# A change to a kernel

A Trainium2 kernel in raw Bass. Each change is traced through the code before it is run; then its result is given, and at the end why.

## The inputs

From the reference program:

~~~python
kernel_name = 'mk_gnn_preln_d4_gnn_r8_7b6047'
~~~

The reference program's inputs, by name, type and shape:

~~~text
x: float32 [6250, 128]
src: int32 [200000]
dst: int32 [200000]
edge_attr_20: float32 [200000, 20]
edge_type_64: int32 [200000]
edge_weight1: float32 [200000, 1]
L0_gnn_W1: float32 [128, 128]
L0_gnn_b1: float32 [128]
L0_gnn_W2: float32 [128, 128]
L0_gnn_b2: float32 [128]
L1_gnn_W_in: float32 [128, 128]
L1_gnn_W_f1: float32 [20, 128]
L1_gnn_b_f1: float32 [128]
L1_gnn_W_f2: float32 [128, 128]
L1_gnn_b_f2: float32 [128]
L1_gnn_W_o1: float32 [128, 128]
L1_gnn_b_o1: float32 [128]
L1_gnn_W_o2: float32 [128, 128]
L1_gnn_b_o2: float32 [128]
L2_gnn_Wl: float32 [128, 128]
L2_gnn_bl: float32 [128]
L2_gnn_Wr: float32 [128, 128]
L2_gnn_br: float32 [128]
L2_gnn_We: float32 [1, 128]
L2_gnn_att: float32 [128]
L2_gnn_bias_out: float32 [128]
L2_gnn_bn_gamma: float32 [128]
L2_gnn_bn_beta: float32 [128]
L3_gnn_rel_embed_weight: float32 [64, 128]
L3_gnn_W: float32 [128, 128]
~~~

## The kernel

This version passes the check below. Parts that the changes do not touch are left out, as marked.

~~~python
from contextlib import ExitStack
import concourse.bass as bass
from concourse import mybir
F32 = mybir.dt.float32
BF16 = mybir.dt.bfloat16
I32 = mybir.dt.int32
ALU = mybir.AluOpType
ACT = mybir.ActivationFunctionType
AX = mybir.AxisListType.X
P = 128
NODES = 6250
D = 128
EDGES = 200000
# ... lines 14 to 16 left out
WIN = (NODES + P - 1) // P
# ... lines 18 to 20 left out
GE = KG * P
U = 4
NG = (EDGES // GE + 1 + WIN + U - 1) // U * U
# ... lines 24 to 37 left out
NL = NG + 2 * U
GP = NL // KG
class Since:
# ... lines 41 to 44 left out
    def passed(self, n, *sems):
        for sem in sems:
            self.counts[sem.name] = self(sem) + n
def flat(ap):
    return ap.rearrange("p a b -> p (a b)")
def program(nc, x, src, dst, attr, etype, weight, W1, b1, W2, b2, W_in, W_f1, b_f1, W_f2, b_f2,
            W_o1, b_o1, W_o2, b_o2, Wl, bl, Wr, br, We, att, bias_out, bn_g, bn_b, rel, WT3, out):
    since = Since()
# ... lines 53 to 61 left out
    with top:
# ... lines 63 to 139 left out
        k.nc, k.since, k.link, k.chain, k.linked, k.sem, k.sb, k.pb = nc, since, link, chain, linked, sem, sb, pb
# ... lines 141 to 157 left out
        k.stage = {n: sem(n) for n in (
            "staged", "turned", "turned_sb", "multiplied", "epilogued", "bulk_act", "bulk_pe",
            "rel_ready", "onehot_ready", "onehot_turned", "onehotT_ready", "summed", "added", "row_used",
            "attr_turned", "attrT_ready", "hidden_ready", "soft1", "soft2", "soft3", "soft4", "soft_ready",
            "filter_ready", "far_ready", "biased", "message_ready", "index_ready", "meta_ready",
            "edge_term", "in1", "in2", "in3", "product", "scores", "diagonal", "spread", "group_max",
            "new_max", "part1", "part2", "part3", "part4", "max_ready", "shrink_in", "shrink", "max_kept",
            "own_max", "below", "clipped", "expd", "prob_ready")}
# ... lines 166 to 204 left out
def pack_edges(k):
    nc, link, sem, sb = k.nc, k.link, k.sem, k.sb
    with ExitStack() as own:
# ... lines 208 to 211 left out
        at = sb(own, "at", [P, 2, JC * RBF])
# ... lines 213 to 290 left out
        for o in range(2):
# ... lines 292 to 323 left out
            k.since.passed(NCH, hot_ready, hot_used)
# ... lines 325 to 359 left out
                    link(dve, nc.vector.tensor_tensor(past[:, :, :], gi[:, :].unsqueeze(2).to_broadcast([GP, KG, WIN]),
                                                      upto[0:GP, 0:WIN].unsqueeze(1).to_broadcast([GP, KG, WIN]), ALU.is_ge))
                    link(dve, nc.vector.tensor_reduce(gw[o][:, :], past[:, :, :], AX, ALU.add))
                    link(dve, nc.vector.scalar_tensor_tensor(groups[:, 0:WIN], groups[:, 0:WIN], -float(GE),
                                                             count[o][:, 0:WIN], ALU.mult, ALU.add))
                    link(dve, nc.vector.tensor_tensor(took[:, :, :], past[:, :, :],
                                                      groups[0:GP, 0:WIN].unsqueeze(1).to_broadcast([GP, KG, WIN]), ALU.mult))
                    link(dve, nc.vector.tensor_reduce(gs[o][:, :], took[:, :, :], AX, ALU.add))
                    link(dve, nc.vector.scalar_tensor_tensor(gs[o][:, :], gi[:, :], float(GE), gs[o][:, :], ALU.mult, ALU.add))
                    link(dve, nc.vector.tensor_scalar(gs[o][:, :], gs[o][:, :], float(EDGES), None, ALU.min))
                    link(dve, nc.vector.tensor_copy(gs_i[o][:, :], gs[o][:, :]))
                    link(dve, nc.vector.tensor_copy(gw_i[o][:, :], gw[o][:, :]))
                    link(dve, nc.vector.tensor_scalar(gb[o][:, :], gw[o][:, :], float(P), None, ALU.mult))
                nc.vector.tensor_copy(run[:, :], first[1][:, :]).then_inc(listed, 1)
            @block.sync
            def _(sp):
                sp.wait_ge(listed, 1)
                for o in range(2):
                    for i, t in enumerate((gw_i[o], gs_i[o])):
                        sp.dma_start(k.lists[o, i, :].rearrange("(p q) -> p q", p=GP), t[:, :]).then_inc(list_out, 16)
                    sp.dma_start(k.bases[o, :].rearrange("(p q) -> p q", p=GP), gb[o][:, :]).then_inc(list_out, 16)
                sp.wait_ge(list_out, 96)
                for o in range(2):
                    sp.dma_start(k.glist[o][:, :, :], k.lists[o, :, :].rearrange("(a i) g -> a i g", a=1)).then_inc(list_in, 16)
                    sp.dma_start(k.gbase[o][:, :], k.bases[o:o + 1, :].broadcast_to([P, NL])).then_inc(list_in, 16)
                sp.wait_ge(list_in, 64)
        pos = sb(own, "pos", [P, J])
        pos_i = sb(own, "pos_i", [P, J], I32)
        place = sb(own, "place", [P, T, WP])
        ranked, placed, based, own_place = (sem(n) for n in ("ranked", "placed", "based", "own_place"))
        pos_ready, pos_out = sem("pos_ready"), sem("pos_out")
        with nc.Block() as block:
            @block.vector
# ... lines 393 to 401 stand in the diff
                    dve.wait_ge(placed, c + 1)
                    nc.vector.tensor_tensor(run[:, :], run[:, :], k.psum[1][:, 0:WP], ALU.add).then_inc(based, 1)
                    nc.vector.tensor_tensor(place[:, :, :], place[:, :, :], hot[:, 0, :, :], ALU.mult).then_inc(own_place, 1)
                    dve.wait_ge(own_place, 2 * c + 1)
                    nc.vector.tensor_reduce(pos[:, cols(c)], place[:, :, :], AX, ALU.add).then_inc(own_place, 1)
                    dve.wait_ge(own_place, 2 * c + 2)
                    one_hot(1, cols(c + 1), 0).then_inc(hot_ready, 1)
                dve.wait_ge(hot_ready, h0 + NCH + 1)
                nc.vector.tensor_copy(pos_i[:, :], pos[:, :]).then_inc(pos_ready, 1)
            @block.tensor
            def _(pe):
# ... lines 413 to 419 stand in the diff
                        n = T - 1 - t
                        nc.tensor.matmul(k.psum[0][:, (t + 1) * WP:T * WP].rearrange("p (t w) -> p t w", w=WP),
                                         k.ones_b[:, :], hot[:, 0, t:t + 1, :].to_broadcast([P, n, WP]),
                                         start=False, stop=t == T - 2)
                    for t in range(T):
                        last = nc.tensor.matmul(k.psum[1][:, 0:WP], k.ones_b[:, :], hot[:, 0, t, :],
                                                start=t == 0, stop=t == T - 1)
                    last.then_inc(ranked, 1)
            @block.sync
            def _(sp):
                sp.wait_ge(pos_ready, 1)
                sp.dma_start(k.epos.rearrange("(p j) a -> p (j a)", p=P), pos_i[:, :]).then_inc(pos_out, 16)
                sp.wait_ge(pos_out, 16)
        k.since.passed(NCH + 1, hot_ready)
def load_nodes(k):
    nc, link, xs = k.nc, k.link, k.xs
    zeroed, x_in = k.sem("zeroed"), k.sem("x_in")
    k.valid = k.sb(k.top, "valid", [P, 1])
    valid_i = k.sb(k.top, "valid_i", [P, 1], I32)
    with nc.Block() as block:
        @block.vector
        def _(dve):
            nc.vector.memset(xs[:, WIN - 1, :], 0.0).then_inc(zeroed, 1)
            dve.wait_ge(x_in, 1)
            link(dve, nc.vector.tensor_copy(k.valid[:, :], valid_i[:, :]))
            link(dve, nc.vector.tensor_scalar(k.valid[:, :], k.valid[:, :], float(LAST), None, ALU.is_lt))
            link(dve, nc.vector.memset(k.near[:, WIN, :], 0.0))
        @block.gpsimd
        def _(pool):
            pool.iota(valid_i[:, :], pattern=[[0, 1]], base=0, channel_multiplier=1).then_inc(x_in, 1)
        @block.sync
        def _(sp):
            sp.wait_ge(zeroed, 1)
# ... lines 453 to 456 left out
def layernorm_relu(k):
# ... lines 458 to 480 left out
    k.since.passed(2, by_act)
def split_near(k, t):
    nc = k.nc
    with nc.Block() as block:
        @block.vector
        def _(dve):
            parts = [k.near[:, 0:WIN, i * D:(i + 1) * D] for i in range(3)]
            split3(nc, lambda ins: k.link(dve, ins), *parts, t[:, :, :], k.acc[:, 0:WIN, 0:D])
def publish(k, t, split):
    nc = k.nc
    if split:
        split_near(k, t)
    out = k.stored
    b = k.since(out)
    with nc.Block() as block:
        @block.sync
        def _(sp):
            if split:
                sp.dma_start(k.table3.rearrange("(w p) c -> p w c", p=P), k.near[:, :, :]).then_inc(out, 16)
                sp.wait_ge(out, b + 16)
            else:
                sp.dma_start(k.table[0:WIN * P, :].rearrange("(w p) c -> p w c", p=P), t[:, :, :]).then_inc(out, 16)
                sp.dma_start(k.table[WIN * P:WP * P, :], k.ones[:, :]).then_inc(out, 16)
                sp.wait_ge(out, b + 32)
    k.since.passed(16 if split else 32, out)
TILES = 7
def node_product(k, W, bias, src, dst, how, add=None):
    assert WIN % TILES == 0
    nc, n = k.nc, TILES * D
    staged, turned, turned_sb, multiplied, epilogued = (k.stage[x] for x in ("staged", "turned", "turned_sb", "multiplied", "epilogued"))
    s, t, ts, m, e = (k.since(x) for x in (staged, turned, turned_sb, multiplied, epilogued))
    all_banks = k.banks[:, :, :].rearrange("p b c -> p (b c)")
    w_sb = k.weights[W][0]
    row = k.rows[bias][0] if bias else None
    turns = WIN // TILES
# ... lines 516 to 525 stand in the diff
                    nc.vector.tensor_tensor(st, src[:, win, 0:D], add[:, win, 0:D], ALU.add).then_inc(staged, 1)
                ps = all_banks[:, 1024:1024 + n].rearrange("p (w d) -> p w d", d=D)
                dve.wait_ge(multiplied, m + i + 1)
                if how == "relu":
                    nc.vector.tensor_scalar(dst[:, win, :], ps, 0.0, None, ALU.max).then_inc(epilogued, 2)
                elif how == "copy":
                    nc.vector.tensor_scalar(dst[:, win, :], ps, 1.0, None, ALU.mult).then_inc(epilogued, 2)
                elif how == "add":
# ... lines 534 to 544 stand in the diff
                pe.wait_ge(staged, s + i + 1)
                for w in range(TILES):
                    last = nc.tensor.transpose(all_banks[:, w * D:(w + 1) * D], k.staging[:, w * D:(w + 1) * D], k.ident[:, :])
                last.then_inc(turned, 1)
                pe.wait_ge(turned_sb, ts + i + 1)
                for w in range(TILES):
                    o = all_banks[:, 1024 + w * D:1024 + (w + 1) * D]
                    last = nc.tensor.matmul(o, k.staging_t[:, w * D:(w + 1) * D], w_sb[:, :], start=True, stop=row is None)
                    if row is not None:
                        last = nc.tensor.matmul(o, k.ones[0:1, :], row[:, :], start=False, stop=True)
                last.then_inc(multiplied, 1)
        @block.scalar
        def _(act):
            with act.Fori(0, turns) as i:
# ... lines 559 to 565 stand in the diff
    nc, link, hs = k.nc, k.link, k.hs
    soft = k.acc[:, 0:WIN, 0:D]
    by_act = k.stage["bulk_act"]
    b = k.since(by_act)
    with nc.Block() as block:
        @block.scalar
        def _(act):
            nc.scalar.activation(soft, hs[:, :, :], ACT.Abs).then_inc(by_act, 1)
            act.wait_ge(by_act, b + 1)
            nc.scalar.activation(soft, soft, ACT.Exp, scale=-1.0).then_inc(by_act, 1)
            act.wait_ge(by_act, b + 2)
            nc.scalar.activation(soft, soft, ACT.Ln, bias=1.0).then_inc(by_act, 1)
        @block.vector
        def _(dve):
            dve.wait_ge(by_act, b + 3)
            link(dve, nc.vector.tensor_scalar(hs[:, :, :], hs[:, :, :], 0.0, -LOG2, ALU.max, ALU.add))
            link(dve, nc.vector.tensor_tensor(hs[:, :, :], hs[:, :, :], soft, ALU.add))
    k.since.passed(3, by_act)
def skewed(eng, *stages):
    most = max(lead for lead, _ in stages)
    for n in range(-most, 0):
        for lead, stage in stages:
            if n + lead >= 0:
                stage(0, n + lead)
    with eng.Fori(0, NG, U) as g:
        for u in range(U):
            for lead, stage in stages:
                stage(g, u + lead)
def landed(g, ahead, each=16):
    return g * (each // U) + (ahead // U + 1) * each
def per_slot(since, sems, each, lead):
    for u, sem in enumerate(sems):
        since.passed(each * (NG // U + (u < lead)), sem)
def window(eng, k, o, g):
# ... lines 600 to 602 left out
def segment_sums(k, o):
    nc, st = k.nc, k.stage
    rel_ready, onehot_ready, summed, added = (st[x] for x in ("rel_ready", "onehot_ready", "summed", "added"))
    width, key = (RW, C_DST) if o == 0 else (MW, M_SRC)
    records = k.erec if o == 0 else k.mrec
    s_rel, s_hot, s_sum, s_add = (k.since(x) for x in (rel_ready, onehot_ready, summed, added))
    s_row, s_pool = [k.since(x) for x in k.rows_in], [k.since(x) for x in k.pool_done]
    lead = 1
    with ExitStack() as own:
# ... lines 612 to 615 left out
        with nc.Block() as block:
# ... lines 617 to 625 left out
            if o == 0:
                @block.gpsimd
                def _(pool):
                    def gather(g, a):
                        pool.wait_ge(k.rows_in[a], s_row[a] + landed(g, a))
                        pool.wait_ge(summed, s_sum + g + a + 1)
                        pool.sem_inc(k.begun, 1)
# ... lines 633 to 639 left out
            def _(dve):
                nc.vector.memset(k.acc[:, :, :], 0.0).then_inc(added, 2)
# ... lines 642 to 651 left out
                def add(g, a):
                    w = window(dve, k, o, g + a)
                    dve.wait_ge(summed, s_sum + U + g + a + 1)
                    dve.wait_ge(added, s_add + 2 + g + a)
                    nc.vector.tensor_tensor(k.acc[:, w, 0:D], k.psum[a % 2][:, 0:D].unsqueeze(1), k.acc[:, w, 0:D],
                                            ALU.add).then_inc(added, 1)
                skewed(dve, (lead, one_hot), (0, add))
            @block.tensor
            def _(pe):
                pe.sem_inc(summed, U)
                def total(g, a):
                    pe.wait_ge(onehot_ready, s_hot + g + a + 1)
                    pe.wait_ge(added, s_add + g + a + 1)
# ... lines 665 to 673 left out
    k.since.passed(NG + lead, rel_ready, onehot_ready)
    k.since.passed(NG + U, summed)
    k.since.passed(NG + 2, added)
# ... lines 677 to 679 left out
def filter_messages(k):
    nc, st = k.nc, k.stage
    names = ("rel_ready", "onehot_ready", "onehot_turned", "onehotT_ready", "attr_turned", "attrT_ready", "hidden_ready",
             "soft1", "soft2", "soft3", "soft4", "soft_ready", "filter_ready", "far_ready", "biased", "index_ready",
             "message_ready")
    (rel_ready, onehot_ready, onehot_turned, onehotT_ready, attr_turned, attrT_ready, hidden_ready, soft1, soft2, soft3,
     soft4, soft_ready, filter_ready, far_ready, biased, index_ready, message_ready) = (st[x] for x in names)
    at = {st[x].name: k.since(st[x]) for x in names}
# ... lines 688 to 690 left out
    with ExitStack() as own:
# ... lines 692 to 703 left out
        padded = k.sem("padded")
        with nc.Block() as block:
            @block.sync
            def _(sp):
                sp.wait_ge(padded, 2)
                sp.dma_start(k.mrec[EDGES:EP, :].rearrange("(p j) c -> p j c", j=8), pad[:, :, :]).then_inc(padded, 16)
                def load(g, a):
                    u = a % U
                    sp.wait_ge(message_ready, at[message_ready.name] + g + a + 1)
                    e0 = first_edge(sp, k, 0, g + a)
                    sp.dma_start(rows[:, u, :, :].rearrange("p q c -> p (q c)"),
                                 k.erec[bass.ds(e0, GE), :].rearrange("(p q) c -> p (q c)", q=KG)).then_inc(k.rows_in[u], 16)
                    sp.dma_start(pos[:, u, :], k.epos[bass.ds(e0, GE), :].rearrange("(p q) c -> p (q c)", q=KG))\
                        .then_inc(k.rows_in[u], 16)
                skewed(sp, (2, load))
                sp.wait_ge(padded, 18)
            @block.gpsimd
            def _(pool):
                def scatter(g, a):
                    pool.wait_ge(message_ready, at[message_ready.name] + U + g + a + 1)
                    pool.sem_inc(k.begun, 1)
                    for q in range(KG):
                        pool.indirect_dma_start(
                            k.mrec[:, :], bass.IndirectOffsetOnAxis(ap=index[:, a, q:q + 1], axis=0), msg[:, a, q, :], None,
                            bounds_check=EDGES - 1, oob_is_err=False).then_inc(k.pool_done[a], 16)
                skewed(pool, (0, scatter))
                for u in range(U):
                    pool.wait_ge(k.pool_done[u], s_pool[u] + 16 * KG * NG // U)
            @block.vector
            def _(dve):
                nc.vector.memset(pad[:, :, :], 0.0).then_inc(padded, 1)
                dve.wait_ge(padded, 1)
                nc.vector.memset(pad_i[:, :, M_SRC:M_SRC + 1], NOWHERE).then_inc(padded, 1)
# ... lines 737 to 742 stand in the diff
                    nc.vector.tensor_scalar(rel[:, u, :], rows[:, u, :, C_DST].bitcast(I32), k.gbase[0][:, bass.ds(g + a, 1)],
                                            None, ALU.subtract).then_inc(rel_ready, 1)
                    dve.wait_ge(rel_ready, at[rel_ready.name] + g + a + 1)
                    for q in range(KG):
                        last = nc.vector.tensor_scalar(hot[:, u, q, :], k.iota_b[:, :], rel[:, u, q:q + 1], None, ALU.is_equal)
                    last.then_inc(onehot_ready, 1)
                def softplus(g, a):
                    b = a % 2
                    dve.wait_ge(soft1, at[soft1.name] + g + a + 1)
                    nc.vector.tensor_scalar(sp_t[:, b, :], hidden_ps[b], k.bf1[:, :], 0.0, ALU.add, ALU.max).then_inc(soft4, 1)
                    dve.wait_ge(soft4, at[soft4.name] + g + a + 1)
                    dve.wait_ge(soft3, at[soft3.name] + g + a + 1)
                    nc.vector.scalar_tensor_tensor(sp_t[:, b, :], sp_t[:, b, :], -LOG2, soft[:, b, :], ALU.add, ALU.add)\
# ... lines 756 to 764 stand in the diff
                    dve.wait_ge(filter_ready, at[filter_ready.name] + g + a + 1)
                    dve.wait_ge(message_ready, at[message_ready.name] + U + g + a)
                    nc.vector.tensor_tensor(tmp[:, :, :], filter_ps[b].rearrange("p (q d) -> p q d", d=D),
                                            b_f2[:, :].unsqueeze(1).to_broadcast([P, KG, D]), ALU.add).then_inc(biased, 1)
                    dve.wait_ge(biased, at[biased.name] + g + a + 1)
                    dve.wait_ge(far_ready, at[far_ready.name] + g + a + 1)
                    for q in range(KG):
                        last = nc.vector.scalar_tensor_tensor(msg[:, u, q, 0:D], tmp[:, q, :], rows[:, u, q, C_WT:C_WT + 1],
                                                              far_ps[b][:, q * D:(q + 1) * D], ALU.mult, ALU.mult)
                    last.then_inc(message_ready, 1)
                skewed(dve, (2, one_hot), (1, softplus), (0, message))
            @block.scalar
            def _(act):
                act.sem_inc(onehotT_ready, 1)
                act.sem_inc(attrT_ready, 1)
                def turn(g, a):
                    u, b = a % U, a % 2
                    act.wait_ge(onehot_turned, at[onehot_turned.name] + g + a + 1)
                    nc.scalar.activation(hot_t[:, u, :], hot_ps, ACT.Copy).then_inc(onehotT_ready, 1)
                    act.wait_ge(attr_turned, at[attr_turned.name] + g + a + 1)
                    nc.scalar.activation(attr_t[:, b, :], attr_ps, ACT.Copy).then_inc(attrT_ready, 1)
                    act.wait_ge(hidden_ready, at[hidden_ready.name] + g + a + 1)
                    nc.scalar.activation(soft[:, b, :], hidden_ps[b], ACT.Abs, bias=k.bf1[:, :]).then_inc(soft1, 1)
                    act.wait_ge(soft1, at[soft1.name] + g + a + 1)
                    nc.scalar.activation(soft[:, b, :], soft[:, b, :], ACT.Exp, scale=-1.0).then_inc(soft2, 1)
                    act.wait_ge(soft2, at[soft2.name] + g + a + 1)
                    nc.scalar.activation(soft[:, b, :], soft[:, b, :], ACT.Ln, bias=1.0).then_inc(soft3, 1)
                skewed(act, (2, turn))
            @block.tensor
            def _(pe):
                def turn(g, a):
                    u = a % U
                    pe.wait_ge(onehot_ready, at[onehot_ready.name] + g + a + 1)
                    pe.wait_ge(onehotT_ready, at[onehotT_ready.name] + g + a + 1)
                    for q in range(KG):
                        last = nc.tensor.transpose(hot_ps[:, q * P:(q + 1) * P], hot[:, u, q, :], k.ident_b[:, :])
                    last.then_inc(onehot_turned, 1)
                    pe.wait_ge(attrT_ready, at[attrT_ready.name] + g + a + 1)
                    for q in range(KG):
                        last = nc.tensor.transpose(attr_ps[:, q * P:(q + 1) * P], rows[:, u, q, 0:RBF], k.ident[:, :])
                    last.then_inc(attr_turned, 1)
                def filters(g, a):
                    b = a % 2
                    pe.wait_ge(soft_ready, at[soft_ready.name] + 2 + g + a + 1)
                    pe.wait_ge(message_ready, at[message_ready.name] + U - 1 + g + a)
                    for q in range(KG):
                        last = nc.tensor.matmul(filter_ps[b][:, q * D:(q + 1) * D], sp_t[:, b, q * P:(q + 1) * P], w_f2[:, :],
                                                start=True, stop=True)
                    last.then_inc(filter_ready, 1)
                    near_rows(pe, k, 0, g + a, far_ps[b], hot_t[:, a % U, :], onehotT_ready, at[onehotT_ready.name] + 1 + g + a + 1)\
                        .then_inc(far_ready, 1)
                def hidden(g, a):
                    b = a % 2
                    pe.wait_ge(attrT_ready, at[attrT_ready.name] + 1 + g + a + 1)
                    pe.wait_ge(soft_ready, at[soft_ready.name] + g + a + 1)
                    nc.tensor.matmul(hidden_ps[b], k.w_f1[:, :], attr_t[:, b, :], start=True, stop=True).then_inc(hidden_ready, 1)
                skewed(pe, (2, turn), (1, filters), (2, hidden))
    since = k.since
    since.passed(NG + 2, rel_ready, onehot_ready, onehot_turned, attr_turned, hidden_ready, soft1, soft2, soft3)
# ... lines 824 to 830 stand in the diff
def near_rows(pe, k, o, g, ps, hot_t, ready, value, stop=True):
    nc = k.nc
    w = window(pe, k, o, g)
    pe.wait_ge(ready, value)
    for q in range(KG):
        for part in range(3):
            last = nc.tensor.matmul(ps[:, q * D:(q + 1) * D], hot_t[:, q * P:(q + 1) * P], k.near[:, w, part * D:(part + 1) * D]
                                    .rearrange("p a d -> p (a d)"), start=part == 0, stop=stop and part == 2)
    return last
def attention(k, layer):
    nc, st, o = k.nc, k.stage, layer
    names = ("rel_ready", "onehot_ready", "onehot_turned", "onehotT_ready", "edge_term", "far_ready", "in1", "in2", "in3",
             "product", "scores", "diagonal", "spread", "group_max", "new_max", "shrink_in", "part1", "part2", "part3", "part4",
             "max_ready", "max_kept", "shrink", "own_max", "below", "clipped", "expd", "prob_ready", "summed", "added")
    (rel_ready, onehot_ready, onehot_turned, onehotT_ready, edge_term, near_ready, in1, in2, in3, product, scores, diagonal,
     spread, group_max, new_max, shrink_in, part1, part2, part3, part4, max_ready, max_kept, shrink, own_max, below, clipped,
     expd, prob_ready, summed, added) = (st[x] for x in names)
    base = {st[x].name: k.since(st[x]) for x in names}
    s_row, s_pool = [k.since(x) for x in k.rows_in], [k.since(x) for x in k.pool_done]
    at = lambda sem, n: base[sem.name] + n
    width, key, other = (RW, C_DST, C_SRC) if o == 0 else (MW, M_SRC, M_DST)
    records = k.erec if o == 0 else k.mrec
    HW = P if o == 0 else P + NTYPE
    We, att = k.wide["We"][0], k.wide["att"][0]
    XW = D + 4
    with ExitStack() as own:
        sb = lambda name, shape, dt=F32: k.sb(own, f"{name}{o}", shape, dt)
        rows, rel = sb("a_rows", [P, U, KG, width]), sb("a_rel", [P, U, KG])
        kind = sb("a_kind", [P, U, KG])
        hot, hot_t = sb("a_hot", [P, 2, KG, HW], BF16), sb("a_hot_t", [P, U, GE], BF16)
        not_t = sb("a_not_t", [P, U, GE], BF16)
        kind_t = sb("a_kind_t", [NTYPE, 2, GE], BF16) if o else None
        far = sb("a_far", [P, U, KG, XW])
# ... lines 864 to 866 left out
        gmax, nmax = sb("a_gmax", [P, 1]), sb("a_nmax", [P, 1])
        rest, parts = sb("a_rest", [P, 2]), sb("a_parts", [P, 2, 4], BF16)
        fall, factor = sb("a_fall", [P, 2]), sb("a_factor", [P, 2])
        under, ex = sb("a_under", [P, 2, KG]), sb("a_ex", [P, 2, KG])
        prob = sb("a_prob", [P, 2, KG, P])
        hot_ps = k.psum[0].bitcast(BF16)
        near_ps, spread_ps, own_ps, sum_ps = k.psum[1:3], k.psum[3], k.psum[4], k.psum[5:7]
        with nc.Block() as block:
            @block.sync
            def _(sp):
                def load(g, a):
                    sp.wait_ge(summed, at(summed, g + a + 1))
                    e0 = first_edge(sp, k, o, g + a)
                    sp.dma_start(rows[:, a % U, :, :].rearrange("p q c -> p (q c)"),
                                 records[bass.ds(e0, GE), :].rearrange("(p q) c -> p (q c)", q=KG)).then_inc(k.rows_in[a % U], 16)
                skewed(sp, (3, load))
            @block.gpsimd
            def _(pool):
                def gather(g, a):
                    u = a % U
                    pool.wait_ge(k.rows_in[u], s_row[u] + landed(g, a))
                    pool.wait_ge(summed, at(summed, g + a + 1))
                    pool.sem_inc(k.begun, 1)
                    for q in range(KG):
                        pool.indirect_dma_start(
                            far[:, u, q, 0:D], None, k.table[:, :],
                            bass.IndirectOffsetOnAxis(ap=rows[:, u, q, other:other + 1].bitcast(I32), axis=0))\
                            .then_inc(k.pool_done[u], 16)
                skewed(pool, (2, gather))
            @block.vector
            def _(dve):
                nc.vector.memset(k.acc[:, :, :], 0.0)
                nc.vector.memset(far[:, :, :, :], 1.0)
# ... lines 900 to 905 stand in the diff
                    u, b = a % U, a % 2
                    dve.wait_ge(k.rows_in[u], s_row[u] + landed(g, a))
                    nc.vector.tensor_scalar(rel[:, u, :], rows[:, u, :, key].bitcast(I32), k.gbase[o][:, bass.ds(g + a, 1)],
                                            None, ALU.subtract).then_inc(rel_ready, 1)
                    if o:
                        nc.vector.tensor_copy(kind[:, u, :], rows[:, u, :, M_TYPE].bitcast(I32)).then_inc(rel_ready, 1)
                    dve.wait_ge(rel_ready, at(rel_ready, (1 + o) * (g + a + 1)))
                    dve.wait_ge(onehot_turned, at(onehot_turned, g + a + 1))
                    for q in range(KG):
                        last = nc.vector.tensor_scalar(hot[:, b, q, 0:P], k.iota_b[:, :], rel[:, u, q:q + 1], None, ALU.is_equal)
                        if o:
                            last = nc.vector.tensor_scalar(hot[:, b, q, P:HW], k.iota_b[:, 0:NTYPE], kind[:, u, q:q + 1], None,
                                                           ALU.is_equal)
                    last.then_inc(onehot_ready, 1)
# ... lines 920 to 926 stand in the diff
                        nc.vector.tensor_tensor(work[:, :, :], near_ps[b].rearrange("p (q d) -> p q d", d=D), far[:, u, :, 0:D],
                                                ALU.add).then_inc(in1, 1)
                        dve.wait_ge(in1, at(in1, g + a + 1))
                        dve.wait_ge(edge_term, at(edge_term, g + a + 1))
                        nc.vector.tensor_tensor(work[:, :, :], work[:, :, :], term[:, b, :, :], ALU.add).then_inc(in2, 1)
                        dve.wait_ge(in2, at(in2, g + a + 1))
                        nc.vector.scalar_tensor_tensor(work[:, :, :], work[:, :, :], 0.2, work[:, :, :], ALU.mult, ALU.max)\
                            .then_inc(in3, 1)
                        dve.wait_ge(in3, at(in3, g + a + 1))
                        nc.vector.tensor_tensor(work[:, :, :], work[:, :, :], att[:, :].unsqueeze(1).to_broadcast([P, KG, D]),
                                                ALU.mult).then_inc(product, 1)
                    else:
                        dve.wait_ge(edge_term, at(edge_term, g + a + 1))
                        nc.vector.tensor_tensor(work[:, :, :], term[:, b, :, :], far[:, u, :, 0:D], ALU.mult).then_inc(product, 1)
                    dve.wait_ge(product, at(product, g + a + 1))
                    nc.vector.tensor_reduce(score[:, u, :], work[:, :, :], AX, ALU.add).then_inc(scores, 1)
                def node_max(g, a):
# ... lines 944 to 950 stand in the diff
                    dve.wait_ge(new_max, at(new_max, n + 1))
                    nc.vector.tensor_tensor(fall[:, b:b + 1], k.top_score[:, w], nmax[:, :], ALU.subtract).then_inc(shrink_in, 1)
                    nc.vector.tensor_copy(parts[:, b, 0:1], nmax[:, :]).then_inc(part1, 1)
                    dve.wait_ge(part1, at(part1, n + 1))
                    nc.vector.tensor_tensor(rest[:, 0:1], nmax[:, :], parts[:, b, 0:1], ALU.subtract).then_inc(part2, 1)
                    dve.wait_ge(part2, at(part2, n + 1))
                    nc.vector.tensor_copy(parts[:, b, 1:2], rest[:, 0:1]).then_inc(part3, 1)
                    dve.wait_ge(part3, at(part3, n + 1))
                    nc.vector.tensor_tensor(parts[:, b, 2:3], rest[:, 0:1], parts[:, b, 1:2], ALU.subtract).then_inc(max_ready, 1)
                    nc.vector.tensor_scalar(k.top_score[:, w], nmax[:, :], 1.0, None, ALU.mult).then_inc(max_kept, 1)
                def under_max(g, a):
                    u, b, n = a % U, a % 2, g + a
                    dve.wait_ge(own_max, at(own_max, n + 1))
                    dve.wait_ge(scores, at(scores, 2 + n + 1))
                    nc.vector.scalar_tensor_tensor(under[:, b, :], own_ps[:, 0:KG], -1.0, score[:, u, :], ALU.mult, ALU.add)\
                        .then_inc(below, 1)
                    dve.wait_ge(below, at(below, 1 + n + 1))
                    nc.vector.tensor_scalar(under[:, b, :], under[:, b, :], 0.0, None, ALU.min).then_inc(clipped, 1)
                def probabilities(g, a):
                    u, b, n = a % U, a % 2, g + a
                    dve.wait_ge(expd, at(expd, n + 1))
                    for q in range(KG):
                        last = nc.vector.tensor_scalar(prob[:, b, q, :], k.iota_b[:, :], rel[:, u, q:q + 1], ex[:, b, q:q + 1],
                                                       ALU.is_equal, ALU.mult)
                    last.then_inc(prob_ready, 1)
                def add(g, a):
                    b, n = a % 2, g + a
                    w = window(dve, k, o, n)
                    dve.wait_ge(summed, at(summed, U + n + 1))
                    dve.wait_ge(shrink, at(shrink, n + 1))
                    dve.wait_ge(added, at(added, 2 + n))
                    nc.vector.scalar_tensor_tensor(k.acc[:, w, 0:D + 1], k.acc[:, w, 0:D + 1], factor[:, b:b + 1],
                                                   sum_ps[b][:, 0:D + 1].unsqueeze(1), ALU.mult, ALU.add).then_inc(added, 1)
                skewed(dve, (0, under_max), (3, one_hot), (0, probabilities), (1, node_max), (2, score_edges), (0, add))
            @block.scalar
            def _(act):
                act.sem_inc(onehotT_ready, 1)
# ... lines 988 to 1008 left out
                def shrinks(g, a):
                    b, n = a % 2, g + a
                    act.wait_ge(shrink_in, at(shrink_in, n + 1))
                    nc.scalar.activation(factor[:, b:b + 1], fall[:, b:b + 1], ACT.Exp).then_inc(shrink, 1)
                def diagonals(g, a):
# ... lines 1014 to 1017 left out
                    last.then_inc(diagonal, 1)
                skewed(act, (0, exps), (3, turn), (1, shrinks), (2, diagonals))
            @block.tensor
            def _(pe):
                pe.sem_inc(onehot_turned, 2)
                def spreads(g, a):
                    u, b, n = a % U, a % 2, g + a
                    pe.wait_ge(diagonal, at(diagonal, n + 1))
                    pe.wait_ge(group_max, at(group_max, n + 1))
                    nc.tensor.matmul(spread_ps, k.ones[:, :], diag[:, b, :, :].rearrange("p q n -> p (q n)"), start=True, stop=False)
                    nc.tensor.matmul(spread_ps, k.floor_b[:, :], not_t[:, u, :], start=False, stop=True).then_inc(spread, 1)
# ... lines 1029 to 1038 left out
                def sums(g, a):
                    u, b, n = a % U, a % 2, g + a
                    pe.wait_ge(prob_ready, at(prob_ready, n + 1))
                    pe.wait_ge(added, at(added, n + 1))
                    for q in range(KG):
                        last = nc.tensor.matmul(sum_ps[b][:, 0:D + 1], prob[:, b, q, :], far[:, u, q, 0:D + 1],
                                                start=q == 0, stop=q == KG - 1)
                    last.then_inc(summed, 1)
                def rows_near(g, a):
                    u, b, n = a % U, a % 2, g + a
                    pe.wait_ge(scores, at(scores, n + 1))
                    if o == 0:
                        near_rows(pe, k, o, n, near_ps[b], hot_t[:, u, :], onehotT_ready, at(onehotT_ready, 1 + n + 1))\
                            .then_inc(near_ready, 1)
                        return
                    w = window(pe, k, o, n)
                    pe.wait_ge(onehotT_ready, at(onehotT_ready, 1 + n + 1))
                    for q in range(KG):
                        cols = slice(q * P, (q + 1) * P)
                        for part in range(3):
                            nc.tensor.matmul(near_ps[b][:, cols], hot_t[:, u, cols], k.near[:, w, part * D:(part + 1) * D]
                                             .rearrange("p a d -> p (a d)"), start=part == 0, stop=False)
                        for part in range(3):
                            last = nc.tensor.matmul(near_ps[b][:, cols], kind_t[:, b, cols], k.rel3[:, part * D:(part + 1) * D],
                                                    start=False, stop=part == 2)
                    last.then_inc(near_ready, 1)
                def own_maxima(g, a):
                    u, b, n = a % U, a % 2, g + a
                    pe.wait_ge(max_ready, at(max_ready, n + 1))
                    pe.wait_ge(below, at(below, n + 1))
                    for q in range(KG):
                        for part in range(3):
                            last = nc.tensor.matmul(own_ps[:, q:q + 1], hot_t[:, u, q * P:(q + 1) * P], parts[:, b, part:part + 1],
                                                    start=part == 0, stop=part == 2)
                    last.then_inc(own_max, 1)
                skewed(pe, (1, spreads), (3, turn), (0, sums), (3, rows_near), (1, own_maxima))
    since = k.since
    since.passed((NG + 3) * (1 + o), rel_ready)
    since.passed(NG + 3, onehot_ready, near_ready, edge_term)
    since.passed(NG + 5, onehot_turned)
# ... lines 1079 to 1086 stand in the diff
    per_slot(since, k.pool_done, 16 * KG, 2)
def gat_output(k):
    nc, link, hs, acc, stat = k.nc, k.link, k.hs, k.acc, k.stat
    by_act, by_pe = k.stage["bulk_act"], k.stage["bulk_pe"]
    b, p = k.since(by_act), k.since(by_pe)
    full = [P, WIN, D]
    spread = lambda t: t.unsqueeze(1).to_broadcast(full)
    with ExitStack() as own:
        part, mean = k.sb(own, "bn_part", [P, D]), k.sb(own, "bn_mean", [P, D])
        scale = k.sb(own, "bn_scale", [P, D])
        with nc.Block() as block:
            @block.vector
            def _(dve):
                link(dve, nc.vector.tensor_scalar(stat[0][:, :], acc[:, 0:WIN, D], 1e-16, None, ALU.add))
                link(dve, nc.vector.reciprocal(stat[0][:, :], stat[0][:, :]))
                link(dve, nc.vector.tensor_tensor(acc[:, 0:WIN, 0:D], acc[:, 0:WIN, 0:D], stat[0][:, :].unsqueeze(2).to_broadcast(full), ALU.mult))
                link(dve, nc.vector.tensor_tensor(hs[:, :, :], hs[:, :, :], acc[:, 0:WIN, 0:D], ALU.add))
                nc.vector.tensor_tensor(hs[:, :, :], hs[:, :, :], spread(k.wide["bias_out"][0][:, :]), ALU.add).then_inc(by_act, 1)
                dve.wait_ge(by_act, b + 2)
                for i, t in enumerate((hs[:, :, :], acc[:, 0:WIN, 0:D])):
                    if i:
                        link(dve, nc.vector.tensor_tensor(t, hs[:, :, :], hs[:, :, :], ALU.mult))
                    link(dve, nc.vector.tensor_scalar(t[:, WIN - 1, :], t[:, WIN - 1, :], k.valid[:, :], None, ALU.mult))
                    nc.vector.tensor_reduce(part[:, :], t.rearrange("p w d -> p d w"), AX, ALU.add).then_inc(by_pe, 1)
                    dve.wait_ge(by_pe, p + 2 * i + 2)
                    if i == 0:
                        link(dve, nc.vector.tensor_scalar(mean[:, :], k.psum[0][:, 0:D], 1.0 / NODES, None, ALU.mult))
                        link(dve, nc.vector.tensor_tensor(hs[:, :, :], hs[:, :, :], spread(mean[:, :]), ALU.subtract))
                    else:
                        nc.vector.tensor_scalar(scale[:, :], k.psum[0][:, 0:D], 1.0 / NODES, 1e-5, ALU.mult, ALU.add).then_inc(by_act, 1)
                dve.wait_ge(by_act, b + 4)
                link(dve, nc.vector.reciprocal(scale[:, :], scale[:, :]))
                link(dve, nc.vector.tensor_tensor(scale[:, :], scale[:, :], k.wide["bn_g"][0][:, :], ALU.mult))
                link(dve, nc.vector.tensor_tensor(hs[:, :, :], hs[:, :, :], spread(scale[:, :]), ALU.mult))
                link(dve, nc.vector.tensor_tensor(hs[:, :, :], hs[:, :, :], spread(k.wide["bn_b"][0][:, :]), ALU.add))
# ... lines 1122 to 1133 left out
    k.since.passed(4, by_act, by_pe)
def relation_output(k):
# ... lines 1136 to 1168 left out
    k.since.passed(2, by_act)
    k.since.passed(4, by_pe)
def store_nodes(k):
# ... lines 1172 to 1179 left out
    k.since.passed(32, out)
# ... lines 1181 to 1199 left out
~~~

## The check

Each version is built for the chip and then run in the instruction-level simulator with its race detector on. The run must end, and the outputs must be finite and agree with the reference within bounds. A version can fail by a data race, a semaphore race, a deadlock, NaN or inf, wrong values, a read of memory that it has not written, or a refusal by the build. The simulator fills memory that was never written with NaN and refuses most reads of bytes that still belong to an earlier tile.

## Change 1, to the kernel above

~~~diff
--- before.py
+++ after.py
@@ -393,9 +393,10 @@
             def _(dve):
                 h0 = k.since(hot_ready)
                 one_hot(1, cols(0), 0).then_inc(hot_ready, 1)
+                dve.sem_inc(based, 1)
                 with dve.Fori(0, NCH) as c:
                     dve.wait_ge(ranked, c + 1)
-                    dve.wait_ge(based, c)
+                    dve.wait_ge(based, c + 1)
                     dve.wait_ge(hot_ready, h0 + c + 1)
                     nc.vector.tensor_tensor(place[:, :, :], k.psum[0][:, 0:T * WP].rearrange("p (t w) -> p t w", w=WP),
                                             run[:, :].unsqueeze(1).to_broadcast([P, T, WP]), ALU.add).then_inc(placed, 1)
@@ -413,7 +414,7 @@
                 h0 = k.since(hot_ready)
                 with pe.Fori(0, NCH) as c:
                     pe.wait_ge(hot_ready, h0 + c + 1)
-                    pe.wait_ge(based, c)
+                    pe.wait_ge(based, c + 1)
                     f = hot[:, 0, :, :].rearrange("p t w -> p (t w)")
                     nc.tensor.matmul(k.psum[0][:, 0:T * WP], k.before_b[:, :], f, start=True, stop=False)
                     for t in range(T - 1):
@@ -516,10 +517,11 @@
     with nc.Block() as block:
         @block.vector
         def _(dve):
+            dve.sem_inc(epilogued, 1)
             with dve.Fori(0, turns) as i:
                 win = bass.ds(i * TILES, TILES)
                 st = k.staging[:, :].rearrange("p (w d) -> p w d", d=D)
-                dve.wait_ge(epilogued, e + i * 2)
+                dve.wait_ge(epilogued, e + 1 + i * 2)
                 if add is None:
                     nc.vector.tensor_scalar(st, src[:, win, 0:D], 1.0, None, ALU.mult).then_inc(staged, 1)
                 else:
@@ -534,11 +536,11 @@
                     nc.vector.tensor_tensor(dst[:, win, :], ps, dst[:, win, :], ALU.add).then_inc(epilogued, 2)
                 else:
                     nc.vector.tensor_scalar(st, ps, 0.2, None, ALU.mult).then_inc(epilogued, 1)
-                    dve.wait_ge(epilogued, e + i * 2 + 1)
+                    dve.wait_ge(epilogued, e + i * 2 + 2)
                     nc.vector.tensor_tensor(st, st, ps, ALU.max).then_inc(k.stage["bulk_pe"], 1)
                     dve.wait_ge(k.stage["bulk_pe"], k.since(k.stage["bulk_pe"]) + i + 1)
                     nc.vector.tensor_tensor(dst[:, win, :], st, dst[:, win, :], ALU.add).then_inc(epilogued, 1)
-            dve.wait_ge(epilogued, e + 2 * turns)
+            dve.wait_ge(epilogued, e + 1 + 2 * turns)
         @block.tensor
         def _(pe):
             with pe.Fori(0, turns) as i:
@@ -559,7 +561,7 @@
                 act.wait_ge(turned, t + i + 1)
                 nc.scalar.activation(k.staging_t[:, :], all_banks[:, 0:n], ACT.Copy).then_inc(turned_sb, 1)
     k.since.passed(turns, staged, turned, turned_sb, multiplied)
-    k.since.passed(2 * turns, epilogued)
+    k.since.passed(2 * turns + 1, epilogued)
     if how == "leaky":
         k.since.passed(turns, k.stage["bulk_pe"])
 def shifted_softplus(k):
@@ -737,6 +739,7 @@
                 nc.vector.memset(msg[:, :, :, :], 0.0).then_inc(message_ready, U)
                 dve.wait_ge(message_ready, at[message_ready.name] + U)
                 dve.sem_inc(soft_ready, 2)
+                dve.sem_inc(index_ready, 1)
                 def one_hot(g, a):
                     u = a % U
                     dve.wait_ge(k.rows_in[u], s_row[u] + landed(g, a, 32))
@@ -756,9 +759,9 @@
                         .then_inc(soft_ready, 1)
                 def message(g, a):
                     u, b = a % U, a % 2
-                    dve.wait_ge(index_ready, at[index_ready.name] + 2 * (g + a))
+                    dve.wait_ge(index_ready, at[index_ready.name] + 1 + 2 * (g + a))
                     nc.vector.tensor_scalar(off[:, :], rel[:, u, :], float(P), FAR, ALU.is_ge, ALU.mult).then_inc(index_ready, 1)
-                    dve.wait_ge(index_ready, at[index_ready.name] + 2 * (g + a) + 1)
+                    dve.wait_ge(index_ready, at[index_ready.name] + 2 * (g + a) + 2)
                     dve.wait_ge(k.pool_done[u], s_pool[u] + landed(g, a, 16 * KG) - 16 * KG)
                     nc.vector.tensor_tensor(index[:, u, :], off[:, :], pos[:, u, :], ALU.add).then_inc(index_ready, 1)
                     nc.vector.tensor_copy(msg[:, u, :, M_SRC:M_SRC + 3].bitcast(I32), rows[:, u, :, C_SRC:C_SRC + 3].bitcast(I32))
@@ -824,7 +827,7 @@
     since.passed(NG + 3, onehotT_ready, attrT_ready, soft_ready)
     since.passed(NG + 1, soft4, filter_ready, far_ready)
     since.passed(NG, biased)
-    since.passed(2 * NG, index_ready)
+    since.passed(2 * NG + 1, index_ready)
     since.passed(NG + U, message_ready)
     per_slot(since, k.rows_in, 32, 2)
     per_slot(since, k.pool_done, 16 * KG, 0)
@@ -900,6 +903,7 @@
                 nc.vector.memset(k.top_score[:, :], -BIG).then_inc(added, 2)
                 dve.wait_ge(added, at(added, 2))
                 dve.sem_inc(summed, U)
+                dve.sem_inc(max_kept, 1)
                 for s, c in ((scores, 2), (group_max, 1), (below, 1)):
                     dve.sem_inc(s, c)
                 def one_hot(g, a):
@@ -920,7 +924,6 @@
                 def score_edges(g, a):
                     u, b = a % U, a % 2
                     dve.wait_ge(k.pool_done[u], s_pool[u] + landed(g, a, 16 * KG))
-                    dve.wait_ge(product, at(product, g + a))
                     dve.wait_ge(scores, at(scores, 2 + g + a))
                     if o == 0:
                         dve.wait_ge(near_ready, at(near_ready, g + a + 1))
@@ -944,7 +947,7 @@
                     b, n = a % 2, g + a
                     w = window(dve, k, o, n)
                     dve.wait_ge(spread, at(spread, n + 1))
-                    dve.wait_ge(max_kept, at(max_kept, n))
+                    dve.wait_ge(max_kept, at(max_kept, 1 + n))
                     nc.vector.tensor_reduce(gmax[:, :], spread_ps, AX, ALU.max).then_inc(group_max, 1)
                     dve.wait_ge(group_max, at(group_max, 1 + n + 1))
                     nc.vector.tensor_tensor(nmax[:, :], gmax[:, :], k.top_score[:, w], ALU.max).then_inc(new_max, 1)
@@ -1079,8 +1082,9 @@
     since.passed(NG + 4, onehotT_ready, scores)
     if o == 0:
         since.passed(NG + 2, in1, in2, in3)
-    since.passed(NG + 2, product, diagonal, group_max, added)
-    since.passed(NG + 1, spread, new_max, shrink_in, part1, part2, part3, max_ready, max_kept, shrink, own_max, below)
+    since.passed(NG + 2, product, diagonal, group_max, added, max_kept)
+    since.passed(NG + 1, spread, new_max, shrink_in, part1, part2, part3, max_ready, shrink, own_max, below)
+    since.passed(1, below)
     since.passed(NG, clipped, expd, prob_ready)
     since.passed(NG + U, summed)
     per_slot(since, k.rows_in, 16, 3)
~~~

### Trace

**Step 1. The diff, hunk by hunk.**
- pack_edges, DVE: a `dve.sem_inc(based, 1)` is added and the `based` wait goes from `c` to `c + 1`. This concerns `run`, `place` and banks 0 and 1.
- pack_edges, PE: the `based` wait goes from `c` to `c + 1`.
- node_product, DVE: `sem_inc(epilogued, 1)` is added and the waits become `e + 1 + i * 2`, `e + i * 2 + 2` and `e + 1 + 2 * turns`. This concerns `staging`.
- node_product, count: `2 * turns + 1` for `epilogued`.
- filter_messages: `sem_inc(index_ready, 1)` is added, with both waits one higher. This concerns `off` and `index`.
- filter_messages, count: `2 * NG + 1` for `index_ready`.
- attention, DVE: `sem_inc(max_kept, 1)` is added.
- attention, score_edges: the first wait on `product` is removed. This concerns `work`.
- attention, node_max: the wait becomes `at(max_kept, 1 + n)`. This concerns `gmax` and `nmax`.
- attention, counts: `max_kept` moves to the `NG + 2` line, `below` stays on the `NG + 1` line, and `since.passed(1, below)` is new.

**Step 2. `based`.** Can PE or DVE start a trip early?
- At c=0 both wait for 1, which `sem_inc` supplies. The first `tensor_tensor(run, ...).then_inc(based, 1)` makes it 2.
- At c=1 both wait for 2, so the update of `run` from trip 0 is complete. At the last trip, c=NCH-1, the wait is NCH, made of 1 plus NCH-1 updates.
- Could the update of trip 0 stand in for the `sem_inc`? It comes after `dve.wait_ge(ranked, 1)`, which needs PE past its own wait, so it cannot.
- The semaphore is created in pack_edges by `sem(n)`, and no base is used. The meaning equals the old one.

**Step 3. `epilogued`.** Take how="relu", with WIN=49, TILES=7 and turns=7.
- The value starts at e and `sem_inc` makes it e+1. Trip 0 waits for e+1. Its epilogue adds 2, giving e+3, and trip 1 waits for e+3.
- Trip 6 waits for e+13, and the final wait is e+15 = e+1+14. The count passes on 15.
- For the leaky case, trip 0 starts at e+1, the first instruction gives e+2, and the wait is `e + i * 2 + 2` = e+2. The last instruction gives e+3. Trip 3 waits for e+7, then e+8, and ends at e+9.
- The printed PE loop waits on `staged` and `turned_sb`, and ACT on `turned`. Neither uses `epilogued`, so no unshifted reader remains there.

**Step 4. `index_ready`.** Let b be the base.
- n=0: the value is b+1 and the wait is b+1. Writing `off` gives b+2, met by the wait `2 * 0 + 2`. Writing `index` gives b+3.
- n=1: the wait is b+3, so `index` of trip 0 has finished reading `off` before `off` is overwritten.
- n=NG-1: the wait is b+2NG-1 and the end value is b+2NG+1, which matches the count. The scatter on Pool waits on `message_ready`, not on this semaphore.

**Step 5. The removed `product` wait.** Does anything still order the new write of `work` after the last product write and its reader?
- The remaining wait is `dve.wait_ge(scores, at(scores, 2 + g + a))`. With 2 seeded, n=1 needs 3, so `tensor_reduce` of trip 0 has completed.
- That reduce was issued after `dve.wait_ge(product, at(product, 1))`, so the product of trip 0 was complete as well.
- At n=0 the old wait asked only for the base. For n=200 the scores wait of 202 implies product 200. The removed wait was therefore implied, and `work` stays protected.
- The increments of `product` are unchanged: NG+2 of them, from lead 2.

**Step 6. `max_kept`.** node_max has lead 1, so it runs NG+1 times.
- n=0 waits for base+1, from `sem_inc`. The `top_score` write gives base+2, and n=1 waits for base+2.
- The end value is base + 1 + (NG+1) = base + NG + 2, which matches the new line. Lines 988 to 1008, 1014 to 1017 and 1029 to 1038 are left out, and no claim is made on them.

**Step 7. `below`.** It stays on the `NG + 1` line and gets another 1. Which total is real?
- The increments are `(below, 1)` in the seeding loop, giving 1, and `.then_inc(below, 1)` in `under_max`.
- The stage is `(0, under_max)`. In `skewed`, the prologue runs a stage only if n + lead >= 0 for n < 0, which is never true for lead 0. It therefore runs NG times.
- The real total is NG+1. The diff adds no increment of `below`.
- `passed` does `self.counts[sem.name] = self(sem) + n`, so the two calls accumulate to NG+2. The recorded count is one above the hardware value after the first attention.

**Step 8. Does a later user read that base?**
- `base = {st[x].name: k.since(st[x]) for x in names}` includes "below", and `k.stage` is shared. The function serves both layers: `o == 0` selects `k.erec`, otherwise `k.mrec` with types and `rel3`. The call lines are left out, but the o=1 branches and `relation_output` show that a second layer exists.
- The first attention has the same base as before. PE `own_maxima(0)` waits for base+1, which the seed meets. DVE waits for base+2 after the first `under_max`. It runs to its end.
- In the second attention, let B be the recorded base; the real value is B-1. The seed makes it B.
- PE `own_maxima(0)` executes `pe.wait_ge(below, at(below, n + 1))`, which is B+1. The value is B, so PE stops before `last.then_inc(own_max, 1)`.
- The only further increment is in DVE `under_max(0)`, behind `dve.wait_ge(own_max, at(own_max, 1))`. That needs the very matmul PE is holding back.
- Each waits for the other. Even past that point, DVE's wait on B+2 would see only B+1. No other printed line increments `below`.

**Step 9. Weighing.** The seeded shifts of steps 2, 3, 4 and 6 balance, and the removed wait is implied by `scores`. The extra `since.passed(1, below)` is harmless in the first attention and certain on every schedule in the second: PE on `below` and DVE on `own_max` block each other. No race or wrong value is met earlier in the printed lines. The forecast is a deadlock in the second attention layer.

Verdict before the run: it deadlocks (chance of passing: 3 in 100).

### Result

The version deadlocked.

~~~text
DeadlockException: Deadlock detected!
simulate(): machine quiescent with 30 timeline(s) still parked — deadlock:
  core 0 I-5152: parked on SemWait { wait: SyncWait { sync_type: semaphore, id: 177, ant_name: Some("rows_in0"), wait_mode: sem_ge_reg, wait_value: None, wait_reg: Some("Pool_tmp_5148") }, receive_overhead_ns: 8 }
  core 0 I-5287: parked on SemWait { wait: SyncWait { sync_type: semaphore, id: 172, ant_name: Some("own_max"), wait_mode: sem_ge_reg, wait_value: None, wait_reg: Some("DVE_tmp_5283") }, receive_overhead_ns: 11 }
  core 0 I-5755: parked on SemWait { wait: SyncWait { sync_type: semaphore, id: 174, ant_name: Some("clipped"), wait_mode: sem_ge_reg, wait_value: None, wait_reg: Some("Activation_tmp_5752") }, receive_overhead_ns: 8 }
  core 0 I-6054: parked on SemWait { wait: SyncWait { sync_type: semaphore, id: 173, ant_name: Some("below"), wait_mode: sem_ge_imm, wait_value: Some(443), wait_reg: None }, receive_overhead_ns: 29 }
[cut]
~~~

## Trying a fix

Steps 7 and 8 found this fault: the new `since.passed(1, below)` records one increment of `below` that no engine makes. In the message, I-6054 is parked on `below` for 443 and I-5287 on `own_max`, the two mutual waits that step 8 names. The message is cut after four timelines.

~~~diff
--- before.py
+++ after.py
@@ -1085,5 +1085,4 @@
     since.passed(NG + 2, product, diagonal, group_max, added, max_kept)
     since.passed(NG + 1, spread, new_max, shrink_in, part1, part2, part3, max_ready, shrink, own_max, below)
-    since.passed(1, below)
     since.passed(NG, clipped, expd, prob_ready)
     since.passed(NG + U, summed)
~~~

Without the line, `below` is recorded as NG + 1, the seed plus NG runs of `under_max`, so the second attention starts from the real value. The other counts balance: `max_kept` NG + 2, `index_ready` 2 * NG + 1, `epilogued` 2 * turns + 1. The removed `product` wait is implied by `scores`. What remains is the risk of a left-out reader of a shifted semaphore, or of a race in the second layer that the deadlock hid; both seem small. Chance of passing: 94 in 100.

The patched version passed the check.

The run confirms the repair: the second attention now ends with correct values and no race reported, though the patched version was not run on a chip. The patch cures the fault by making the recorded total of `below` match its increments. It adds no wait and gives up no overlap and no part of the seeded shifts. The forecast's worry about left-out readers did not come true, but no run tested a single hunk alone.

## Why change 1 failed

The rule comes from the code: `passed` accumulates, and `k.since` hands the sum to the next call as its base, so the recorded total has to equal the increments made. Before the change, one entry of `below` in the `NG + 1` line did this, covering the seed and the runs of `under_max`. A chip would hang too, on the code's arithmetic (not run); the Trainium skill's page on debugging hangs lists unsatisfiable semaphore waits as a usual cause.

The trace in hindsight. The forecast of a deadlock was right, and steps 7 and 8 decided it. Step 8 inferred the second call from the `o` branches, since the call lines are left out; the deadlock, and its end once the surplus was removed, bear that out. The seeded shifts of `based`, `epilogued`, `index_ready` and `max_kept` and the removed `product` wait all stand in the patched version, which passes, so the check finds no fault in them. Step 6 left the unprinted ACT and PE lines open; the pass shows no fault there, under the check.

To carry over. When a change edits the totals recorded for semaphores that a later call uses as its base, add up seeds and increments for each one and compare with the sum of all recording calls. A surplus of one shows only at the next use.
